# A change to a kernel

A Trainium2 kernel in raw Bass. Each change is traced through the code before it is run; then its result is given, and at the end why.

## The inputs

From the reference program:

~~~python
kernel_name = 'mk_adaln_d1_jaxref_r8_b23a58'
~~~

The reference program's inputs, by name, type and shape:

~~~text
L0_attn_x: float32 [2, 2048, 128]
L0_attn_Wi: float32 [384, 128]
L0_attn_conv_w: float32 [192, 1, 4]
L0_attn_conv_b: float32 [192]
L0_attn_Wg: float32 [384, 192]
L0_attn_bg: float32 [384]
L0_attn_forget_base: float32 [192]
L0_attn_Wo: float32 [128, 192]
L0_ffn_centroids: float32 [8, 128]
L0_ffn_ln_g: float32 [8, 128]
L0_ffn_ln_b: float32 [8, 128]
L0_ffn_w1: float32 [8, 128, 512]
L0_ffn_b1: float32 [8, 512]
L0_ffn_w2: float32 [8, 512, 128]
L0_ffn_b2: float32 [8, 128]
L0_c: float32 [2, 128]
L0_wmod: float32 [128, 768]
~~~

## The kernel

This version passes the check below. Parts that the changes do not touch are left out, as marked.

~~~python
from contextlib import ExitStack
import concourse.bass as bass
from concourse import mybir
ALU = mybir.AluOpType
ACT = mybir.ActivationFunctionType
AX = mybir.AxisListType
F32 = mybir.dt.float32
BF16 = mybir.dt.bfloat16
I32 = mybir.dt.int32
U32 = mybir.dt.uint32
P = 128
EPS = 1e-5
CONV_B, BG_F, BG_I, FORGET, CONV_W, LN_G, LN_B, COND, CENT, B1, SMALL = 0, 3, 6, 9, 12, 24, 32, 40, 42, 50, 82
def ge(eng, sem, value):
    if isinstance(value, int) and value <= 0:
        return
    eng.wait_ge(sem, value)
def ge_apart(eng, sem, value, passed):
    ge(eng, sem, value)
    if not isinstance(value, int):
        eng.sem_inc(passed, 1)
def adaln_block_kernel(nc, x_d, WiT_d, WgT_d, WoT_d, small_d, w1_d, w2_d, b2_d, wmod_d, out_d):
    B, T, D = x_d.shape
    HID = WgT_d.shape[0]
    E, _, F = w1_d.shape
    TC = 256
    NC = T // TC
    NJ = TC // P
    NI = B * NJ
    NT = B * T // P
    HH = HID - P
    FJ = F // P
    G = 3
    NP = NT + E - 1
    RING = 6
    HALF = RING // 2
    PAY = 2 * D + 4
    REG = B * T + P
    NM = 4 * G
    assert B == 2 and HH == 64 and D == P and T % TC == 0 and (NP - 3) % RING == 0
    ctx = ExitStack()
    with ctx:
        def sb(name, shape, dt=F32):
            return ctx.enter_context(nc.sbuf_tensor(name, shape, dt))
        def ps(name):
            return ctx.enter_context(nc.psum_tensor(name, [P, 512], F32))
        def sem(name):
            return ctx.enter_context(nc.semaphore(name))
        rows_d = nc.dram_tensor("rows_d", [E * REG + (E - 1) * P, PAY], F32, kind="Internal").ap()
        WiT = sb("WiT", [P, 2 * HID])
        WgA = sb("WgA", [P, 2 * HID])
        WgH = sb("WgH", [P, 2 * HID])
# ... lines 53 to 56 left out
        WoHg = sb("WoHg", [P, D])
        small = sb("small", [P, SMALL])
        wmod = sb("wmod", [P, 6 * D])
        w1 = sb("w1", [P, E * F])
        b2B = sb("b2B", [P, E * D])
        ident = sb("ident", [P, P])
        below = sb("below", [P, P], BF16)
        ones = sb("ones", [P, P], BF16)
# ... lines 65 to 71 left out
        silu = sb("silu", [P, B])
        siluB = sb("siluB", [P, B, P])
        modT = sb("modT", [P, 4])
        modB = sb("modB", [P, B, 4, D])
        gaB, sbB, cbB, gbB = (modB[:, :, n, :] for n in range(4))
        gbdiff = sb("gbdiff", [P, D])
        mtmp = sb("mtmp", [P, 2, 2, B, D])
        decay = sb("decay", [P, 5, G])
        bgh = sb("bgh", [P, 2 * G])
        xs = sb("xs", [P, NC, NI, D])
        up = sb("up", [P, G, 3 + T])
        uc = sb("uc", [P, 3, G, TC])
        gg = sb("gg", [P, G, T])
        n1 = sb("n1", [P, NI, D])
        hT = sb("hT", [P, B, TC])
        st = sb("st", [P, 3, NI, 6])
        mv = sb("mv", [P, 3, NI, 2])
        ve = sb("ve", [P, 3, NI])
        rs = sb("rs", [P, 3, NI])
        tf = sb("tf", [P, G, TC])
        ti = sb("ti", [P, G, TC])
        av = sb("av", [P, G, TC])
        bt = sb("bt", [P, G, TC])
        vx = sb("vx", [P, G, TC])
        hh = sb("hh", [P, G, TC])
        hc = sb("hc", [P, G])
        gh = sb("gh", [P, G, TC])
        h2 = sb("h2", [P, NI, D])
        h2T = sb("h2T", [P, NI, P])
        pay = sb("pay", [P, 2, NI, PAY])
        am = sb("am", [P, NI])
        oh = sb("oh", [P, 2, NI, E])
        em = sb("em", [P, NI])
        O = sb("O", [P, B, NC * NJ, E], BF16)
        w2 = up[:, :, :].rearrange("p g t -> p (g t)")[:, 0:E * F]
        base = sb("base", [P, E])
        place = sb("place", [P, NI * E])
# ... lines 109 to 116 left out
        eoi = sb("eoi", [P, NP], I32)
        rowi = sb("rowi", [P, NP], I32)
        pg = sb("pg", [P, RING, PAY])
        six = sb("six", [P, RING], U32)
        og = sb("og", [P, RING, D])
        gs = sb("gs", [P, 2, D])
        t1 = sb("t1", [P, 2, D])
        xT = sb("xT", [P, P])[:, :]
        ta = sb("ta", [P, 2])
        al = sb("al", [P, 2])
        w1c = sb("w1c", [P, 2, F])
        hTs = sb("hTs", [P, 2, F])
        psT = [ps("psT0"), ps("psT1")]
        psM = [ps(f"psM{g}") for g in range(G)]
        psA = ps("psA")
        psO = [ps("psO0"), ps("psO1")]
        psH, psY = [[psM[0], psM[1]], [psM[2], psA]], [psO[0], psO[1]]
        s_small, s_wmod, s_wi, s_wg, s_wo = sem("small_in"), sem("wmod_in"), sem("wi_in"), sem("wg_in"), sem("wo_in")
        s_x = [sem(f"x{c}_in") for c in range(NC)]
        s_ew, s_out = sem("experts_in"), sem("out_written")
        s_id0, s_const, s_zero, s_iota = sem("ident_zeroed"), sem("ident"), sem("zeroed"), sem("iotas")
        s_modB, s_gab = sem("modB_copied"), sem("gates_bounded")
        s_cond, s_silu, s_siluB, s_mod, s_modev = sem("cond_tanh"), sem("silu"), sem("siluB"), sem("mod_mm"), sem("mod_copied")
        s_prep, s_dexp, s_decay, s_wog, s_wgd = sem("prep"), sem("decay_exp"), sem("decay"), sem("wo_gated"), sem("wg_diag")
        s_st = [sem(f"ln{n}_stats") for n in range(3)]
        s_mv = [sem(f"ln{n}_mean_var") for n in range(3)]
        s_ve = [sem(f"ln{n}_var_eps") for n in range(3)]
        s_rs = [sem(f"ln{n}_rstd") for n in range(3)]
        s_n1, s_xt, s_hT = sem("n1"), sem("x_turned"), sem("hT")
        s_mm, s_ev = sem("proj_mm"), sem("proj_read")
        s_up, s_conv, s_a, s_sq, s_y, s_beta = sem("u_copied"), sem("conv"), sem("alpha"), sem("alpha_sq"), sem("one_less_sq"), sem("beta")
        s_v, s_xin, s_scan, s_carry, s_g = sem("gated_beta"), sem("rec_in"), sem("scan"), sem("carry"), sem("gelu_h")
        s_rank, s_place, s_dest, s_ids = sem("ranks_mm"), sem("place_steps"), sem("destinations"), sem("token_numbers")
        s_op, s_x1, s_n2, s_h2m, s_h2 = sem("wo_mm"), sem("x1"), sem("n2"), sem("h2_scaled"), sem("h2")
        s_rm, s_r, s_xn = sem("gb_h2"), sem("resid"), sem("xn")
        s_h2p, s_h2T, s_aff, s_am, s_ar = sem("h2_turned"), sem("h2T"), sem("aff_mm"), sem("aff_max"), sem("aff_read")
        s_rt, s_O, s_row = sem("route_steps"), sem("onehot"), [sem(f"rows_written{h}") for h in range(2)]
        s_dummy, s_free = sem("empty_pages_written"), sem("free_rows")
# ... lines 155 to 158 left out
        s_sct = [sem(f"scattered{q}") for q in range(RING)]
        s_pt, s_pxT, s_p1, s_p2 = sem("page_turned"), sem("page_xT"), sem("page_mm1"), sem("page_mm2")
        s_w1c = [sem("page_w1_act"), sem("page_w1_dve")]
        s_h = [sem("page_h_act"), sem("page_h_dve")]
        s_al, s_t1 = [sem(f"page_alpha{h}") for h in range(2)], [sem(f"page_y{h}") for h in range(2)]
        s_ta, s_gs, s_t2, s_o = sem("page_tanh"), sem("page_gate"), sem("page_yg"), sem("page_out")
        ORDER = ("u0", "u1", "u2", "gate0", "forget0", "gate1", "forget1", "gate2", "forget2", "input0", "input1",
                 "input2")
        INS, GATES = ("u0", "u1", "u2", "gate0", "gate1", "gate2"), ("forget0", "forget1", "forget2", "input0", "input1", "input2")
        def nth_in(c, k):
            return k if c == 0 else NM * c - 6 + ORDER.index(INS[k])
        def nth_gate(c, k):
            return NM * c + 6 + (ORDER.index(GATES[k]) if c + 1 < NC else k)
        def tm(s):
            return bass.ds(s * TC, TC)
        def table(eng, tab, k, n, top):
            return nc.values_load_multi_w_load_instructions(
                tab[0:1, bass.ds(k, n)], engines=[eng.engine], min_val=0, max_val=top,
                skip_runtime_bounds_check_because="the counts that the tables are made of add up to the tokens")[1]
        def experts(eng, k, n):
            return table(eng, eoi, k, n, E - 1)
        def bc(ap, n):
            return ap.unsqueeze(1).to_broadcast([P, n, ap.shape[-1]])
        block = ctx.enter_context(nc.Block())
        @block.sync
        def _(sp):
            sp.dma_start(small[:, :], small_d).then_inc(s_small, 16)
            sp.dma_start(wmod[:, :], wmod_d).then_inc(s_wmod, 16)
            def load_x(c):
                for b in range(B):
                    sp.dma_start(xs[:, c, b * NJ:(b + 1) * NJ, :],
                                 x_d[b, c * TC:(c + 1) * TC, :].rearrange("(j p) d -> p j d", p=P)).then_inc(s_x[c], 16)
            load_x(0)
            sp.dma_start(WiT[:, :], WiT_d).then_inc(s_wi, 16)
# ... lines 193 to 210 left out
            for e in range(E // 2):
                sp.dma_start(rows_d[bass.ds(free[e], P), :], empty[:, :]).then_inc(s_dummy, 16)
            def fetch(k, q, row):
                sp.dma_start(pg[:, q, :], rows_d[bass.ds(row, P), :]).then_inc(s_gat[q], 16)
            sp.wait_ge(s_dummy, 16 * (2 * E - 1))
            for h in range(2):
# ... lines 217 to 229 left out
            for k in range(first, NP):
                sp.wait_ge(s_o, k - RING + 1)
                sp.wait_ge(s_six, k - RING + 1)
                fetch(k, k % RING, starts[k - first])
        @block.tensor
        def _(pe):
            pe.wait_ge(s_wmod, 16)
            pe.wait_ge(s_silu, 2)
            for n in range(2):
                mm = pe.matmul(psA[:, 2 * n:2 * n + 2], wmod[:, n * D:(n + 1) * D], silu[:, :], start=True, stop=True)
            mm.then_inc(s_mod, 1)
            pe.wait_ge(s_siluB, B)
            for b in range(B):
                pe.matmul(psO[b][:, :], siluB[:, b, :], wmod[:, 2 * D:6 * D], start=True, stop=True).then_inc(s_mod, 1)
            def turn_x(c):
                for b in range(B):
                    ge(pe, s_h2T, 2 * (c - 5) + b + 1)
                    ge(pe, s_n1, NI * c + NJ * (b + 1))
                    for j in range(NJ):
                        mm = pe.transpose(psT[b][:, j * P:(j + 1) * P], n1[:, b * NJ + j, :], ident[:, :])
                    mm.then_inc(s_xt, 1)
            def project(n, parts):
                ge(pe, s_ev, n - G + 1)
                for out, lhsT, rhs, start, stop in parts:
                    mm = pe.matmul(out, lhsT, rhs, start=start, stop=stop, skip_group_check=True)
                mm.then_inc(s_mm, 1)
            def project_in(c, k):
                n = nth_in(c, k)
                ring = psM[n % G]
                ch = HID * (1 - k // 3)
                g = k % 3
                if g < 2:
                    project(n, [(ring[:, 0:TC], WiT[:, ch:ch + P], hT[:, g, :], True, True)])
                else:
                    project(n, [(ring[b * HH:(b + 1) * HH, 0:TC], WiT[:, ch + P:ch + HID], hT[:, b, :], True, True)
                                for b in range(B)])
            def project_gate(c, k):
                n = nth_gate(c, k)
                ring = psM[n % G]
                o = HID * (k // 3)
                g = k % 3
                if g < 2:
                    half = slice(g * HH, (g + 1) * HH)
                    project(n, [(ring[:, 0:TC], WgA[:, o:o + P], uc[:, c % 3, g, :], True, False),
                                (ring[:, 0:TC], WgH[half, o:o + P], uc[half, c % 3, 2, :], False, True)])
                else:
                    project(n, [(ring[:, 0:TC], WgD[:, k // 3, :], uc[:, c % 3, 2, :], True, False)]
                            + [(ring[b * HH:(b + 1) * HH, 0:TC], WgA[:, o + P:o + HID], uc[:, c % 3, b, :], False, True)
                               for b in range(B)])
            def project_out(c):
                ge(pe, s_g, c + 1)
                ge(pe, s_x1, 2 * c)
                for b in range(B):
                    half = slice(b * HH, (b + 1) * HH)
                    for j in range(NJ):
                        out = psO[b][:, j * D:(j + 1) * D]
                        pe.matmul(out, gh[:, b, j * P:(j + 1) * P], WoAg[:, b, :], start=True, stop=False)
                        mm = pe.matmul(out, gh[half, 2, j * P:(j + 1) * P], WoHg[half, :], start=False, stop=True)
                    mm.then_inc(s_op, 1)
            def turn_h2(c):
                for b in range(B):
                    ge(pe, s_h2, 2 * c + b + 1)
                    ge(pe, s_hT, 2 * min(c + 4, NC - 1) + b + 1)
                    for j in range(NJ):
                        mm = pe.transpose(psT[b][:, j * P:(j + 1) * P], h2[:, b * NJ + j, :], ident[:, :])
                    mm.then_inc(s_h2p, 1)
            def affinities(c):
                ge(pe, s_ar, c)
                ge(pe, s_place, 4 * (c - 1) + 2)
                for b in range(B):
                    ge(pe, s_h2T, 2 * c + b + 1)
                    for j in range(NJ):
                        i = b * NJ + j
                        mm = pe.matmul(psA[:, i * E:(i + 1) * E], h2T[:, i, :], small[:, CENT:CENT + E],
                                       start=True, stop=True)
                mm.then_inc(s_aff, 1)
            def ranks(c):
                ge(pe, s_O, 2 * c + 2)
                ge(pe, s_place, 4 * c)
                ge(pe, s_ar, c + 1)
                onehot = lambda i: O[:, i // NJ, c * NJ + i % NJ, :]
                for i in range(NI + 1):
                    out = psA[:, (NI + i) * E:(NI + i + 1) * E]
                    for n in range(i):
                        mm = pe.matmul(out, ones[:, :], onehot(n), start=(n == 0), stop=(n == NI - 1))
                    if i < NI:
                        mm = pe.matmul(out, below[:, :], onehot(i), start=(i == 0), stop=True)
                mm.then_inc(s_rank, 1)
            pe.wait_ge(s_const, 1)
            for s in range(-2, NC + 1):
# ... lines 320 to 324 left out
                for name in ORDER:
                    if name in INS and 0 <= s + 1 < NC:
                        ge(pe, s_hT, 2 * (s + 1) + 2)
                        project_in(s + 1, INS.index(name))
                    if name in GATES and 0 <= s < NC:
# ... lines 330 to 341 left out
                if s + 2 < NC:
                    turn_x(s + 2)
                if 0 <= s - 2 < NC:
                    turn_h2(s - 2)
            affinities(NC - 2)
            ranks(NC - 2)
            turn_h2(NC - 1)
            affinities(NC - 1)
            ranks(NC - 1)
            def turn_page(k, q, lap):
                pe.wait_ge(s_gat[q], 16 * (lap + 1))
                ge(pe, s_pxT, k)
                pe.transpose(psT[0][:, 0:P], pg[:, q, 0:D], ident[:, :]).then_inc(s_pt, 1)
            def up_page(k, q):
                pe.wait_ge(s_pxT, k + 1)
                for half in range(2):
                    pe.wait_ge(s_w1c[half], k + 1)
                    for j in range(FJ // 2):
                        f = (half * FJ // 2 + j) * P
                        mm = pe.matmul(psH[q % 2][half][:, j * P:(j + 1) * P], w1c[:, q % 2, f:f + P], xT, start=True,
                                       stop=True)
                    mm.then_inc(s_p1, 1)
            def down_page(k, q, lap, e):
                ge(pe, s_t1[q % 2], HALF * lap + q // 2)
                for j in range(FJ):
                    if j % (FJ // 2) == 0:
                        pe.wait_ge(s_h[2 * j // FJ], k + 1)
                    mm = pe.matmul(psY[q % 2][:, 0:D], hTs[:, q % 2, j * P:(j + 1) * P],
                                   w2[:, bass.ds(e * F + j * D, D)], start=(j == 0), stop=(j == FJ - 1))
                mm.then_inc(s_p2, 1)
            turn_page(0, 0, 0)
            up_page(0, 0)
            turn_page(1, 1, 0)
            def page(k, q, lap, es):
                if not isinstance(k, int) or k + 1 < NP:
                    up_page(k + 1, q + 1)
                if not isinstance(k, int) or k + 2 < NP:
                    turn_page(k + 2, (q + 2) % RING, lap + (q + 2) // RING)
                down_page(k, q, lap, es[q])
# ... lines 381 to 388 left out
                    page(lap * RING + q, q, lap, es)
            es = experts(pe, NP // RING * RING, NP % RING)
            for k in range(NP // RING * RING, NP):
                page(k, k % RING, k // RING, es)
        @block.scalar
        def _(act):
            act.wait_ge(s_small, 16)
            act.activation(silu[:, :], small[:, COND:COND + B], ACT.Tanh, scale=0.5).then_inc(s_cond, 1)
            act.wait_ge(s_prep, 3)
            act.activation(decay[:, 1, :], decay[:, 0, :], ACT.Exp).then_inc(s_dexp, 1)
            def scale_hT(c):
                for b in range(B):
                    ge(act, s_xt, 2 * c + b + 1)
                    if c:
                        ge(act, s_mm, nth_in(c - 1, 5) + 1)
                    act.activation(hT[:, b, :], psT[b][:, 0:TC], ACT.Identity, bias=modT[:, b:b + 1],
                                   scale=modT[:, 2 + b:3 + b]).then_inc(s_hT, 1)
            def read_in(c, k):
                n = nth_in(c, k)
                g = k % 3
                ge(act, s_mm, n + 1)
                if k < 3:
                    act.activation(up[:, g, bass.ds(c * TC + 3, TC)], psM[n % G][:, 0:TC], ACT.Copy).then_inc(s_up, 1)
                    if g == 0:
                        ge(act, s_xin, c - 2)
                    act.activation(uc[:, c % 3, g, :], psM[n % G][:, 0:TC], ACT.Identity,
                                   bias=small[:, CONV_B + g:CONV_B + g + 1],
                                   scale=small[:, CONV_W + 9 + g:CONV_W + 10 + g]).then_inc(s_ev, 1)
                else:
                    act.activation(gg[:, g, tm(c)], psM[n % G][:, 0:TC], ACT.Gelu).then_inc(s_ev, 1)
            def read_gate(c, k):
                n = nth_gate(c, k)
                ge(act, s_mm, n + 1)
                if k == 3:
                    ge(act, s_v, c)
                act.activation((tf, ti)[k // 3][:, k % 3, :], psM[n % G][:, 0:TC], ACT.Tanh,
                               bias=bgh[:, k:k + 1], scale=0.5).then_inc(s_ev, 1)
            def alpha(c):
                ge(act, s_scan, 3 * c)
                for g in range(G):
                    ge(act, s_ev, nth_gate(c, g) + 1)
                    act.activation(av[:, g, :], tf[:, g, :], ACT.Exp, bias=decay[:, 4, g:g + 1],
                                   scale=decay[:, 4, g:g + 1]).then_inc(s_a, 1)
                ge(act, s_a, 3 * c + 3)
                act.activation(tf[:, :, :], av[:, :, :], ACT.Square).then_inc(s_sq, 1)
            def beta(c):
                ge(act, s_y, c + 1)
                act.activation(bt[:, :, :], bt[:, :, :], ACT.Sqrt, bias=epsc[:, :]).then_inc(s_beta, 1)
            def copy_h2T(c):
                for b in range(B):
                    ge(act, s_h2p, 2 * c + b + 1)
                    ge(act, s_aff, c)
                    act.activation(h2T[:, b * NJ:(b + 1) * NJ, :].rearrange("p j t -> p (j t)"), psT[b][:, 0:TC],
                                   ACT.Copy).then_inc(s_h2T, 1)
            for s in range(-2, NC + 2):
                if s == -1:
                    act.wait_ge(s_zero, 1)
                if s == 0:
                    act.wait_ge(s_prep, 5)
                for name in ORDER:
                    if name in INS and 0 <= s + 1 < NC:
                        read_in(s + 1, INS.index(name))
                    if name in GATES and 0 <= s < NC:
                        read_gate(s, GATES.index(name))
                if 0 <= s < NC:
                    if s == 0:
                        act.wait_ge(s_decay, 8)
                        act.wait_ge(s_iota, 1)
                    alpha(s)
                if s + 2 < NC:
                    if s < -1:
                        act.wait_ge(s_modev, 2)
                    scale_hT(s + 2)
                if s == -1:
                    for b in range(B):
                        act.wait_ge(s_mod, 2 + b)
                        act.activation(modB[:, b, :, :].rearrange("p n d -> p (n d)"), psO[b][:, :],
                                       ACT.Copy).then_inc(s_modB, 1)
                if 0 <= s < NC:
                    beta(s)
                if s >= 2:
                    copy_h2T(s - 2)
            def scale_page(k, q, e):
                if not isinstance(k, int) or k >= 2:
                    act.wait_ge(s_p1, 2 * k - 3)
                act.activation(w1c[:, q % 2, 0:F // 2], w1[:, bass.ds(e * F, F // 2)], ACT.Copy).then_inc(s_w1c[0], 1)
                act.wait_ge(s_pt, k + 1)
                ge(act, s_p1, 2 * k)
                act.activation(xT, psT[0][:, 0:P], ACT.Identity, bias=small[:, bass.ds(LN_B + e, 1)],
                               scale=small[:, bass.ds(LN_G + e, 1)]).then_inc(s_pxT, 1)
            def page(k, q, lap, es):
                act.wait_ge(s_p1, 2 * k + 1)
                ge(act, s_p2, k - 1)
                for j in range(FJ // 2):
                    h = act.activation(hTs[:, q % 2, j * P:(j + 1) * P], psH[q % 2][0][:, j * P:(j + 1) * P], ACT.Relu,
                                       bias=small[:, bass.ds(es[q] * FJ + (B1 + j), 1)])
                h.then_inc(s_h[0], 1)
                if not isinstance(k, int) or k + 2 < NP:
                    scale_page(k + 2, q, es[q + 2])
                act.wait_ge(s_gat[q], 16 * (lap + 1))
                ge(act, s_al[q % 2], HALF * lap + q // 2)
                act.activation(ta[:, q % 2:q % 2 + 1], pg[:, q, 2 * D:2 * D + 1], ACT.Tanh, scale=0.5).then_inc(s_ta, 1)
            act.wait_ge(s_free, 1)
            free = table(act, freei, E // 2, E // 2, E * REG - P)
            for e in range(E // 2):
                act.dma_start(rows_d[bass.ds(free[e], P), :], empty[:, :]).then_inc(s_dummy, 16)
            act.wait_ge(s_tabs, 1)
            es = experts(act, 0, RING + 2)
# ... lines 497 to 509 left out
        def _(dve):
            v = dve
            steps = [0]
            def prep(ins):
                ins.then_inc(s_prep, 1)
                steps[0] += 1
                v.wait_ge(s_prep, steps[0])
            v.wait_ge(s_small, 16)
            prep(v.tensor_scalar(decay[:, 0, :], small[:, FORGET:FORGET + G], -1.0, None, ALU.mult))
            prep(v.tensor_tensor(decay[:, 3, :], small[:, FORGET:FORGET + G], decay[:, 0, :], ALU.max))
            prep(v.tensor_scalar(decay[:, 0, :], decay[:, 3, :], -1.0, None, ALU.mult))
            prep(v.tensor_scalar(bgh[:, :], small[:, BG_F:BG_F + 2 * G], 0.5, None, ALU.mult))
            prep(v.tensor_scalar(decay[:, 3, :], small[:, FORGET:FORGET + G], 0.0, -4.0, ALU.max, ALU.mult))
            v.wait_ge(s_cond, 1)
            v.scalar_tensor_tensor(out=silu[:, :], in0=silu[:, :], scalar=1.0, in1=small[:, COND:COND + B],
                                   op0=ALU.add, op1=ALU.mult).then_inc(s_silu, 1)
            v.wait_ge(s_silu, 1)
# ... lines 527 to 529 left out
            for b in range(B):
                v.tensor_scalar(siluB[:, b, :], zeros[:, :], 0.0, silu[:, b:b + 1], ALU.mult,
                                ALU.add).then_inc(s_siluB, 1)
            v.wait_ge(s_mod, 1)
            v.tensor_copy(modT[:, 0:2], psA[:, 0:2]).then_inc(s_modev, 1)
            v.tensor_scalar(modT[:, 2:4], psA[:, 2:4], 1.0, None, ALU.add).then_inc(s_modev, 1)
            def ln_stats(n, c, tile):
                for i in range(NI):
                    v.bn_stats(st[:, n, i, :], tile(i)).then_inc(s_st[n], 1)
                ge_apart(v, s_st[n], NI * c + NI, s_passed[0])
                for i in range(NI):
                    v.bn_aggr(mv[:, n, i, :], st[:, n, i, :]).then_inc(s_mv[n], 1)
            def ln_out(n, c, tile, out, done):
                ge(v, s_rs[n], c + 1)
                for i in range(NI):
                    v.tensor_scalar(out(i), tile(i), mv[:, n, i, 0:1], rs[:, n, i:i + 1], ALU.subtract,
                                    ALU.mult).then_inc(done, 1)
            def conv_ready(c):
                ge(v, s_ev, nth_in(c, 2) + 1)
                ge(v, s_up, 3 * c + 3)
            def conv_tap(c, n):
                for g in range(G):
                    ge(v, s_conv, 9 * c + 3 * n + g - 5)
                    w = CONV_W + 3 * (3 - n) + g
                    v.scalar_tensor_tensor(out=uc[:, c % 3, g, :], in0=up[:, g, bass.ds(c * TC + 3 - n, TC)],
                                           scalar=small[:, w:w + 1], in1=uc[:, c % 3, g, :], op0=ALU.mult,
                                           op1=ALU.add).then_inc(s_conv, 1)
            def residual(c):
                for b in range(B):
                    ge(v, s_op, 2 * c + b + 1)
                    xb = xs[:, c, b * NJ:(b + 1) * NJ, :].rearrange("p j d -> p (j d)")
                    v.tensor_tensor(xb, xb, psO[b][:, 0:NJ * D], ALU.add).then_inc(s_x1, 1)
                v.wait_ge(s_x1, 2 * c + 2)
            def modulated(c):
                ge(v, s_h2p, 2 * c)
                ge(v, s_rm, 2 * c)
                ge(v, s_xn, NI * c)
                ln_out(1, c, lambda i: xs[:, c, i, :], lambda i: h2[:, i, :], s_n2)
            def shift(c):
                for b in range(B):
                    ge(v, s_h2m, 2 * c + b + 1)
                    hb = h2[:, b * NJ:(b + 1) * NJ, :]
                    v.tensor_tensor(hb, hb, bc(sbB[:, b, :], NJ), ALU.add).then_inc(s_h2, 1)
                v.wait_ge(s_h2, 2 * c + 2)
            def rows(c):
                ge(v, s_row[c % 2], 16 * NI * (c // 2))
                ln_out(2, c, lambda i: h2[:, i, :], lambda i: pay[:, c % 2, i, 0:D], s_xn)
                for b in range(B):
                    ge(v, s_rm, 2 * c + b + 1)
                    rb = pay[:, c % 2, b * NJ:(b + 1) * NJ, D:2 * D]
                    v.tensor_tensor(rb, rb, xs[:, c, b * NJ:(b + 1) * NJ, :], ALU.add).then_inc(s_r, 1)
            def gate_input(c):
                ge(v, s_beta, c + 1)
                v.scalar_tensor_tensor(out=vx[:, :, :], in0=ti[:, :, :], scalar=1.0, in1=bt[:, :, :],
                                       op0=ALU.add, op1=ALU.mult).then_inc(s_v, 1)
            def scan(c, g):
                if g == 0:
                    ge(v, s_xin, c + 1)
                    ge(v, s_g, c)
                    ge(v, s_carry, c)
                v.tensor_tensor_scan(hh[:, g, :], av[:, g, :], vx[:, g, :], hc[:, g:g + 1] if c else 0.0, ALU.mult,
                                     ALU.add).then_inc(s_scan, 1)
            def carry(c):
                ge(v, s_scan, 3 * c + 3)
                v.tensor_copy(hc[:, :], hh[:, :, TC - 1]).then_inc(s_carry, 1)
            aff = psA[:, 0:NI * E].rearrange("p (i e) -> p i e", e=E)
            def largest(c):
                ge(v, s_aff, c + 1)
                v.tensor_reduce(am[:, :], aff, AX.X, ALU.max).then_inc(s_am, 1)
            def equals(c):
                ge(v, s_am, c + 1)
                v.tensor_tensor(oh[:, 0, :, :], aff, am[:, :].unsqueeze(2).to_broadcast([P, NI, E]),
                                ALU.is_equal).then_inc(s_ar, 1)
                ge(v, s_row[c % 2], 16 * NI * (c // 2))
                v.tensor_copy(pay[:, c % 2, :, 2 * D], am[:, :]).then_inc(s_rt, 1)
            def numbers(c):
                ge(v, s_ar, c + 1)
                v.tensor_tensor(oh[:, 1, :, :], oh[:, 0, :, :], bc(iotaE[:, :], NI), ALU.mult).then_inc(s_rt, 1)
            def first(c):
                ge(v, s_rt, 3 * c + 2)
                v.tensor_reduce(em[:, :], oh[:, 1, :, :], AX.X, ALU.min).then_inc(s_rt, 1)
            def onehot(c):
                ge(v, s_rt, 3 * c + 3)
                for b in range(B):
                    v.tensor_tensor(O[:, b, bass.ds(c * NJ, NJ), :], bc(iotaE[:, :], NJ),
                                    em[:, b * NJ:(b + 1) * NJ].unsqueeze(2).to_broadcast([P, NJ, E]),
                                    ALU.is_equal).then_inc(s_O, 1)
            def gates_of_modulation():
                v.wait_ge(s_gab, 11)
                prep(v.tensor_tensor(gbdiff[:, :], gbB[:, 1, :], gbB[:, 0, :], ALU.subtract))
                v.wait_ge(s_wo, 48)
                v.scalar_tensor_tensor(out=WoAg[:, :, :], in0=gaB[:, :, :], scalar=0.5, in1=bc(WoA[:, :], B),
                                       op0=ALU.mult, op1=ALU.mult).then_inc(s_wog, 1)
                for b in range(B):
                    half = slice(b * HH, (b + 1) * HH)
                    v.scalar_tensor_tensor(out=WoHg[half, :], in0=WoH[half, :], scalar=0.5, in1=gaB[half, b, :],
                                           op0=ALU.mult, op1=ALU.mult).then_inc(s_wog, 1)
            def split_weights():
                v.wait_ge(s_wg, 48)
                v.wait_ge(s_zero, 1)
                for n in range(2):
                    o = HID * n + P
                    for b in range(B):
                        half = slice(b * HH, (b + 1) * HH)
                        v.tensor_copy(WgD[half, n, half], WgH[half, o:o + HH]).then_inc(s_wgd, 1)
# ... lines 635 to 651 left out
            def places(c):
# ... lines 653 to 656 left out
                v.wait_ge(s_place, 4 * c + 1)
                v.tensor_tensor(base[:, :], base[:, :], psA[:, 2 * NI * E:(2 * NI + 1) * E], ALU.add).then_inc(s_place, 1)
                by_t = place[:, :].rearrange("p (b j e) -> p b j e", b=B, e=E)
                v.tensor_tensor(by_t, by_t, O[:, :, bass.ds(c * NJ, NJ), :], ALU.mult).then_inc(s_place, 1)
                v.wait_ge(s_place, 4 * c + 3)
                v.tensor_reduce(placef[:, :], by_e(place[:, :]), AX.X, ALU.add).then_inc(s_place, 1)
# ... lines 663 to 738 left out
            def tab(ins):
                ins.then_inc(s_tab, 1)
                tb[0] += 1
                v.wait_ge(s_tab, tb[0])
# ... lines 743 to 752 left out
            tab(v.tensor_reduce(eof[:, 0, :], ends[:, :, :], AX.X, ALU.add))
            v.tensor_scalar(eoi[:, :], eof[:, 0, :], float(E - 1), None, ALU.min).then_inc(s_tabs, 1)
            tab(v.tensor_scalar(wide, pages, -float(P), float(REG), ALU.mult, ALU.add))
            tab(v.tensor_tensor(endw[:, :, :], ends[:, :, :], wide.unsqueeze(1).to_broadcast([P, NP, E]), ALU.mult))
# ... lines 757 to 759 left out
            def relu_h(k, q, e):
                v.wait_ge(s_p1, 2 * k + 2)
                ge(v, s_p2, k - 1)
                for j in range(FJ // 2, FJ):
                    n = j - FJ // 2
                    h = v.tensor_scalar(hTs[:, q % 2, j * P:(j + 1) * P], psH[q % 2][1][:, n * P:(n + 1) * P],
                                        small[:, bass.ds(e * FJ + (B1 + j), 1)], 0.0, ALU.add, ALU.max)
                h.then_inc(s_h[1], 1)
            def copy_w1(k, q, e):
                ge(v, s_p1, 2 * k - 2)
                v.tensor_copy(w1c[:, q % 2, F // 2:F], w1[:, bass.ds(e * F + F // 2, F // 2)]).then_inc(s_w1c[1], 1)
            def page(k, q, lap, es):
                if not isinstance(k, int) or k + 1 < NP:
                    relu_h(k + 1, q + 1, es[q + 1])
                if not isinstance(k, int) or k + 2 < NP:
                    copy_w1(k + 2, q, es[q + 2])
                two = q % 2
                v.wait_ge(s_gat[q], 16 * (lap + 1))
                v.scalar_tensor_tensor(out=gs[:, two, :], in0=gbdiff[:, :], scalar=pg[:, q, 2 * D + 2:2 * D + 3],
                                       in1=gbB[:, 0, :], op0=ALU.mult, op1=ALU.add).then_inc(s_gs, 1)
                v.wait_ge(s_ta, k + 1)
                v.tensor_scalar(al[:, two:two + 1], ta[:, two:two + 1], 1.0, 0.5, ALU.add, ALU.mult).then_inc(s_al[two], 1)
                e = es[q]
                v.wait_ge(s_p2, k + 1)
                v.tensor_tensor(t1[:, two, :], psY[two][:, 0:D], b2B[:, bass.ds(e * D, D)], ALU.add).then_inc(s_t1[two], 1)
                v.wait_ge(s_t1[two], HALF * lap + q // 2 + 1)
                v.wait_ge(s_gs, k + 1)
                v.wait_ge(s_al[two], HALF * lap + q // 2 + 1)
                v.scalar_tensor_tensor(out=t1[:, two, :], in0=t1[:, two, :], scalar=al[:, two:two + 1],
                                       in1=gs[:, two, :], op0=ALU.mult, op1=ALU.mult).then_inc(s_t2, 1)
                v.wait_ge(s_t2, k + 1)
                ge(v, s_sct[q], 16 * lap)
                v.tensor_tensor(og[:, q, :], t1[:, two, :], pg[:, q, D:2 * D], ALU.add).then_inc(s_o, 1)
            v.wait_ge(s_tabs, 1)
            v.wait_ge(s_ew, 48)
# ... lines 795 to 808 left out
        def _(pool):
            g = pool
            g.memset(ident[:, :], 0.0).then_inc(s_id0, 1)
            g.memset(below[:, :], 1.0)
            g.memset(up[:, :, 0:3], 0.0)
# ... lines 814 to 821 left out
            def rstd(n, c):
                ge_apart(g, s_mv[n], NI * c + NI, s_passed[1])
                g.tensor_scalar(ve[:, n, :], mv[:, n, :, 1], EPS, None, ALU.add).then_inc(s_ve[n], 1)
                ge(g, s_ve[n], c + 1)
                g.tensor_tensor(rs[:, n, :], ve[:, n, :], mhalf[:, :], ALU.pow).then_inc(s_rs[n], 1)
            def bound_gates():
                done = [0]
                def step(ins):
                    ins.then_inc(s_gab, 1)
                    done[0] += 1
                    g.wait_ge(s_gab, done[0])
# ... lines 833 to 841 left out
            def modulate(c):
                for b in range(B):
                    ge(g, s_n2, NI * c + NJ * (b + 1))
                    hb = h2[:, b * NJ:(b + 1) * NJ, :]
                    g.tensor_tensor(hb, hb, bc(cbB[:, b, :], NJ), ALU.mult).then_inc(s_h2m, 1)
            def gate_h2(c):
                rstd(2, c)
                ge(g, s_row[c % 2], 16 * NI * (c // 2))
                for b in range(B):
                    ge(g, s_h2, 2 * c + b + 1)
                    g.tensor_tensor(pay[:, c % 2, b * NJ:(b + 1) * NJ, D:2 * D], h2[:, b * NJ:(b + 1) * NJ, :],
                                    bc(gbB[:, b, :], NJ), ALU.mult).then_inc(s_rm, 1)
                    g.iota(pay[:, c % 2, b * NJ:(b + 1) * NJ, 2 * D + 1], pattern=[[P, NJ]], base=b * T + c * TC,
                           channel_multiplier=1, allow_small_or_imprecise_dtypes=True).then_inc(s_ids, 1)
            def dispatch(c, tiles):
                ge(g, s_ids, 2 * c + 2)
                ge(g, s_xn, NI * c + NI)
                ge(g, s_r, 2 * c + 2)
                ge(g, s_rt, 3 * c + 1)
                ge(g, s_dest, c + 1)
                for i in tiles:
                    g.indirect_dma_start(out=rows_d, out_offset=bass.IndirectOffsetOnAxis(
                        ap=placei[:, c % 2, i:i + 1], axis=0), in_=pay[:, c % 2, i, :], in_offset=None).then_inc(s_row[c % 2], 16)
            def one_less_square(c):
                ge(g, s_sq, c + 1)
                ge(g, s_v, c)
                g.tensor_scalar(bt[:, :, :], tf[:, :, :], -1.0, 1.0, ALU.mult, ALU.add).then_inc(s_y, 1)
            def rec_input(c):
                ge(g, s_v, c + 1)
                g.tensor_tensor(vx[:, :, :], vx[:, :, :], uc[:, c % 3, :, :], ALU.mult).then_inc(s_xin, 1)
            def gated(c):
                ge(g, s_scan, 3 * c + 3)
                ge(g, s_op, 2 * c)
                g.tensor_tensor(gh[:, :, :], gg[:, :, tm(c)], hh[:, :, :], ALU.mult).then_inc(s_g, 1)
            rstd(0, 0)
            g.wait_ge(s_zero, 1)
            g.affine_select(out=below[:, :], in_=below[:, :], compare_op=ALU.is_gt, fill=0.0, base=0,
                            pattern=[[1, P]], channel_multiplier=-1)
            g.memset(pay[:, :, :, 2 * D + 3], 0.0)
            for b in range(B):
                g.memset(pay[:, :, b * NJ:(b + 1) * NJ, 2 * D + 2], float(b))
            g.memset(empty[:, 0:2 * D + 1], 0.0)
            g.memset(empty[:, 2 * D + 2:PAY], 0.0)
            g.memset(empty[:, 2 * D + 1:2 * D + 2], float(2 * B * T))
            g.iota(iotaE[:, :], pattern=[[1, E]], base=-E, channel_multiplier=0, allow_small_or_imprecise_dtypes=True)
            g.iota(iotaP[:, :], pattern=[[1, NP]], base=0, channel_multiplier=0, allow_small_or_imprecise_dtypes=True)
            g.iota(base[:, :], pattern=[[REG, E]], base=0, channel_multiplier=0, allow_small_or_imprecise_dtypes=True)
            g.memset(onesf[:, :], 1.0).then_inc(s_iota, 1)
            for s in range(-1, NC + 1):
# ... lines 891 to 918 left out
            def scatter(k, q, lap):
                ge_apart(g, s_gat[q], 16 * (lap + 1), s_passed[1])
                ge_apart(g, s_sct[q], 16 * lap, s_passed[1])
                g.tensor_copy(six[:, q:q + 1], pg[:, q, 2 * D + 1:2 * D + 2]).then_inc(s_six, 1)
                g.wait_ge(s_six, k + 1)
                ge_apart(g, s_o, k + 1, s_passed[1])
                g.indirect_dma_start(out=out_d, out_offset=bass.IndirectOffsetOnAxis(ap=six[:, q:q + 1], axis=0),
                                     in_=og[:, q, :], in_offset=None, bounds_check=B * T - 1,
                                     oob_is_err=False).then_inc(s_sct[q], 16)
# ... lines 928 to 936 left out
def kernel(**inputs):
# ... lines 938 to 941 left out
    def groups(v):
        return _np.stack([v[:P], v[:P], _np.concatenate([v[P:], v[P:]])], axis=1)
    H = a["L0_attn_Wg"].shape[1]
    bg = a["L0_attn_bg"]
    cw = a["L0_attn_conv_w"][:, 0, :]
    small = _np.concatenate(
        [groups(a["L0_attn_conv_b"]), groups(bg[:H]), groups(bg[H:]), groups(a["L0_attn_forget_base"])]
        + [groups(cw[:, k]) for k in range(cw.shape[1])]
        + [a["L0_ffn_ln_g"].T, a["L0_ffn_ln_b"].T, a["L0_c"].T, a["L0_ffn_centroids"].T, a["L0_ffn_b1"].reshape(-1, P).T], axis=1)
# ... lines 951 to 957 left out
    args = [nc.dram_tensor(n, v.shape, mybir.dt.from_np(v.dtype), kind="ExternalInput").ap() for n, v in arrays.items()]
    shape = a["L0_attn_x"].shape
    out = nc.dram_tensor("out", (shape[0] * shape[1], shape[2]), F32, kind="ExternalOutput").ap()
# ... lines 961 to 964 left out
~~~

## The check

Each version is built for the chip and then run in the instruction-level simulator with its race detector on. The run must end, and the outputs must be finite and agree with the reference within bounds. A version can fail by a data race, a semaphore race, a deadlock, NaN or inf, wrong values, a read of memory that it has not written, or a refusal by the build. The simulator fills memory that was never written with NaN and refuses most reads of bytes that still belong to an earlier tile. The race detector takes semaphore waits and drains, with what follows from them, as order. Queue order serves between TensorE's matmuls and transposes, except in the row-tile case below; on another engine it does not order a compute instruction's write after an earlier compute instruction's read, whatever the distance. It also counts as data races, when nothing orders them, two engines on one PSUM bank and 32-partition quadrant, reads included; two matmuls from different row tiles of one tiling mode into one bank and quadrant; and two Pool instructions in which different Q7 cores both read or both write the same 16 partitions, the cores being counted from each operand's start partition. A wait on an engine's compute instruction covers its earlier compute instructions. Most reads of SBUF or PSUM bytes last written under another tensor's name are refused, padding included.

## Change 1, to the kernel above

~~~diff
--- before.py
+++ after.py
@@ -37,6 +37,7 @@
     PAY = 2 * D + 4
     REG = B * T + P
     NM = 4 * G
+    BANKS = 5
     assert B == 2 and HH == 64 and D == P and T % TC == 0 and (NP - 3) % RING == 0
     ctx = ExitStack()
     with ctx:
@@ -126,11 +127,11 @@
         al = sb("al", [P, 2])
         w1c = sb("w1c", [P, 2, F])
         hTs = sb("hTs", [P, 2, F])
-        psT = [ps("psT0"), ps("psT1")]
-        psM = [ps(f"psM{g}") for g in range(G)]
+        psT = ps("psT")
+        psM = [ps(f"psM{n}") for n in range(BANKS)]
         psA = ps("psA")
-        psO = [ps("psO0"), ps("psO1")]
-        psH, psY = [[psM[0], psM[1]], [psM[2], psA]], [psO[0], psO[1]]
+        psO = ps("psO")
+        psH, psY = [[psM[0], psM[1]], [psM[2], psM[3]]], [psM[4], psO]
         s_small, s_wmod, s_wi, s_wg, s_wo = sem("small_in"), sem("wmod_in"), sem("wi_in"), sem("wg_in"), sem("wo_in")
         s_x = [sem(f"x{c}_in") for c in range(NC)]
         s_ew, s_out = sem("experts_in"), sem("out_written")
@@ -239,23 +240,25 @@
                 mm = pe.matmul(psA[:, 2 * n:2 * n + 2], wmod[:, n * D:(n + 1) * D], silu[:, :], start=True, stop=True)
             mm.then_inc(s_mod, 1)
             pe.wait_ge(s_siluB, B)
-            for b in range(B):
-                pe.matmul(psO[b][:, :], siluB[:, b, :], wmod[:, 2 * D:6 * D], start=True, stop=True).then_inc(s_mod, 1)
+            for b, bank in enumerate((psO, psA)):
+                if b:
+                    pe.wait_ge(s_modev, 2)
+                pe.matmul(bank[:, :], siluB[:, b, :], wmod[:, 2 * D:6 * D], start=True, stop=True).then_inc(s_mod, 1)
             def turn_x(c):
                 for b in range(B):
-                    ge(pe, s_h2T, 2 * (c - 5) + b + 1)
+                    ge(pe, s_h2T, c - 4)
                     ge(pe, s_n1, NI * c + NJ * (b + 1))
                     for j in range(NJ):
-                        mm = pe.transpose(psT[b][:, j * P:(j + 1) * P], n1[:, b * NJ + j, :], ident[:, :])
+                        mm = pe.transpose(psT[:, (b * NJ + j) * P:(b * NJ + j + 1) * P], n1[:, b * NJ + j, :], ident[:, :])
                     mm.then_inc(s_xt, 1)
             def project(n, parts):
-                ge(pe, s_ev, n - G + 1)
+                ge(pe, s_ev, n - BANKS + 1)
                 for out, lhsT, rhs, start, stop in parts:
                     mm = pe.matmul(out, lhsT, rhs, start=start, stop=stop, skip_group_check=True)
                 mm.then_inc(s_mm, 1)
             def project_in(c, k):
                 n = nth_in(c, k)
-                ring = psM[n % G]
+                ring = psM[n % BANKS]
                 ch = HID * (1 - k // 3)
                 g = k % 3
                 if g < 2:
@@ -265,7 +268,7 @@
                                 for b in range(B)])
             def project_gate(c, k):
                 n = nth_gate(c, k)
-                ring = psM[n % G]
+                ring = psM[n % BANKS]
                 o = HID * (k // 3)
                 g = k % 3
                 if g < 2:
@@ -278,26 +281,26 @@
                                for b in range(B)])
             def project_out(c):
                 ge(pe, s_g, c + 1)
-                ge(pe, s_x1, 2 * c)
+                ge(pe, s_x1, c)
                 for b in range(B):
                     half = slice(b * HH, (b + 1) * HH)
                     for j in range(NJ):
-                        out = psO[b][:, j * D:(j + 1) * D]
+                        out = psO[:, (b * NJ + j) * D:(b * NJ + j + 1) * D]
                         pe.matmul(out, gh[:, b, j * P:(j + 1) * P], WoAg[:, b, :], start=True, stop=False)
                         mm = pe.matmul(out, gh[half, 2, j * P:(j + 1) * P], WoHg[half, :], start=False, stop=True)
-                    mm.then_inc(s_op, 1)
+                mm.then_inc(s_op, 1)
             def turn_h2(c):
                 for b in range(B):
                     ge(pe, s_h2, 2 * c + b + 1)
-                    ge(pe, s_hT, 2 * min(c + 4, NC - 1) + b + 1)
+                    ge(pe, s_hT, 2 * min(c + 4, NC - 1) + 2)
                     for j in range(NJ):
-                        mm = pe.transpose(psT[b][:, j * P:(j + 1) * P], h2[:, b * NJ + j, :], ident[:, :])
+                        mm = pe.transpose(psT[:, (b * NJ + j) * P:(b * NJ + j + 1) * P], h2[:, b * NJ + j, :], ident[:, :])
                     mm.then_inc(s_h2p, 1)
             def affinities(c):
                 ge(pe, s_ar, c)
                 ge(pe, s_place, 4 * (c - 1) + 2)
                 for b in range(B):
-                    ge(pe, s_h2T, 2 * c + b + 1)
+                    ge(pe, s_h2T, c + 1)
                     for j in range(NJ):
                         i = b * NJ + j
                         mm = pe.matmul(psA[:, i * E:(i + 1) * E], h2T[:, i, :], small[:, CENT:CENT + E],
@@ -351,7 +354,7 @@
             def turn_page(k, q, lap):
                 pe.wait_ge(s_gat[q], 16 * (lap + 1))
                 ge(pe, s_pxT, k)
-                pe.transpose(psT[0][:, 0:P], pg[:, q, 0:D], ident[:, :]).then_inc(s_pt, 1)
+                pe.transpose(psT[:, 0:P], pg[:, q, 0:D], ident[:, :]).then_inc(s_pt, 1)
             def up_page(k, q):
                 pe.wait_ge(s_pxT, k + 1)
                 for half in range(2):
@@ -398,30 +401,30 @@
             act.activation(decay[:, 1, :], decay[:, 0, :], ACT.Exp).then_inc(s_dexp, 1)
             def scale_hT(c):
                 for b in range(B):
-                    ge(act, s_xt, 2 * c + b + 1)
+                    ge(act, s_xt, 2 * c + 2)
                     if c:
                         ge(act, s_mm, nth_in(c - 1, 5) + 1)
-                    act.activation(hT[:, b, :], psT[b][:, 0:TC], ACT.Identity, bias=modT[:, b:b + 1],
+                    act.activation(hT[:, b, :], psT[:, b * TC:(b + 1) * TC], ACT.Identity, bias=modT[:, b:b + 1],
                                    scale=modT[:, 2 + b:3 + b]).then_inc(s_hT, 1)
             def read_in(c, k):
                 n = nth_in(c, k)
                 g = k % 3
                 ge(act, s_mm, n + 1)
                 if k < 3:
-                    act.activation(up[:, g, bass.ds(c * TC + 3, TC)], psM[n % G][:, 0:TC], ACT.Copy).then_inc(s_up, 1)
+                    act.activation(up[:, g, bass.ds(c * TC + 3, TC)], psM[n % BANKS][:, 0:TC], ACT.Copy).then_inc(s_up, 1)
                     if g == 0:
                         ge(act, s_xin, c - 2)
-                    act.activation(uc[:, c % 3, g, :], psM[n % G][:, 0:TC], ACT.Identity,
+                    act.activation(uc[:, c % 3, g, :], psM[n % BANKS][:, 0:TC], ACT.Identity,
                                    bias=small[:, CONV_B + g:CONV_B + g + 1],
                                    scale=small[:, CONV_W + 9 + g:CONV_W + 10 + g]).then_inc(s_ev, 1)
                 else:
-                    act.activation(gg[:, g, tm(c)], psM[n % G][:, 0:TC], ACT.Gelu).then_inc(s_ev, 1)
+                    act.activation(gg[:, g, tm(c)], psM[n % BANKS][:, 0:TC], ACT.Gelu).then_inc(s_ev, 1)
             def read_gate(c, k):
                 n = nth_gate(c, k)
                 ge(act, s_mm, n + 1)
                 if k == 3:
                     ge(act, s_v, c)
-                act.activation((tf, ti)[k // 3][:, k % 3, :], psM[n % G][:, 0:TC], ACT.Tanh,
+                act.activation((tf, ti)[k // 3][:, k % 3, :], psM[n % BANKS][:, 0:TC], ACT.Tanh,
                                bias=bgh[:, k:k + 1], scale=0.5).then_inc(s_ev, 1)
             def alpha(c):
                 ge(act, s_scan, 3 * c)
@@ -435,11 +438,9 @@
                 ge(act, s_y, c + 1)
                 act.activation(bt[:, :, :], bt[:, :, :], ACT.Sqrt, bias=epsc[:, :]).then_inc(s_beta, 1)
             def copy_h2T(c):
-                for b in range(B):
-                    ge(act, s_h2p, 2 * c + b + 1)
-                    ge(act, s_aff, c)
-                    act.activation(h2T[:, b * NJ:(b + 1) * NJ, :].rearrange("p j t -> p (j t)"), psT[b][:, 0:TC],
-                                   ACT.Copy).then_inc(s_h2T, 1)
+                ge(act, s_h2p, 2 * c + 2)
+                ge(act, s_aff, c)
+                act.activation(h2T[:, :, :].rearrange("p i t -> p (i t)"), psT[:, :], ACT.Copy).then_inc(s_h2T, 1)
             for s in range(-2, NC + 2):
                 if s == -1:
                     act.wait_ge(s_zero, 1)
@@ -462,7 +463,7 @@
                 if s == -1:
                     for b in range(B):
                         act.wait_ge(s_mod, 2 + b)
-                        act.activation(modB[:, b, :, :].rearrange("p n d -> p (n d)"), psO[b][:, :],
+                        act.activation(modB[:, b, :, :].rearrange("p n d -> p (n d)"), (psO, psA)[b][:, :],
                                        ACT.Copy).then_inc(s_modB, 1)
                 if 0 <= s < NC:
                     beta(s)
@@ -474,7 +475,7 @@
                 act.activation(w1c[:, q % 2, 0:F // 2], w1[:, bass.ds(e * F, F // 2)], ACT.Copy).then_inc(s_w1c[0], 1)
                 act.wait_ge(s_pt, k + 1)
                 ge(act, s_p1, 2 * k)
-                act.activation(xT, psT[0][:, 0:P], ACT.Identity, bias=small[:, bass.ds(LN_B + e, 1)],
+                act.activation(xT, psT[:, 0:P], ACT.Identity, bias=small[:, bass.ds(LN_B + e, 1)],
                                scale=small[:, bass.ds(LN_G + e, 1)]).then_inc(s_pxT, 1)
             def page(k, q, lap, es):
                 act.wait_ge(s_p1, 2 * k + 1)
@@ -555,11 +556,10 @@
                                            scalar=small[:, w:w + 1], in1=uc[:, c % 3, g, :], op0=ALU.mult,
                                            op1=ALU.add).then_inc(s_conv, 1)
             def residual(c):
-                for b in range(B):
-                    ge(v, s_op, 2 * c + b + 1)
-                    xb = xs[:, c, b * NJ:(b + 1) * NJ, :].rearrange("p j d -> p (j d)")
-                    v.tensor_tensor(xb, xb, psO[b][:, 0:NJ * D], ALU.add).then_inc(s_x1, 1)
-                v.wait_ge(s_x1, 2 * c + 2)
+                ge(v, s_op, c + 1)
+                xc = xs[:, c, :, :].rearrange("p i d -> p (i d)")
+                v.tensor_tensor(xc, xc, psO[:, :], ALU.add).then_inc(s_x1, 1)
+                v.wait_ge(s_x1, c + 1)
             def modulated(c):
                 ge(v, s_h2p, 2 * c)
                 ge(v, s_rm, 2 * c)
@@ -871,7 +871,7 @@
                 g.tensor_tensor(vx[:, :, :], vx[:, :, :], uc[:, c % 3, :, :], ALU.mult).then_inc(s_xin, 1)
             def gated(c):
                 ge(g, s_scan, 3 * c + 3)
-                ge(g, s_op, 2 * c)
+                ge(g, s_op, c)
                 g.tensor_tensor(gh[:, :, :], gg[:, :, tm(c)], hh[:, :, :], ALU.mult).then_inc(s_g, 1)
             rstd(0, 0)
             g.wait_ge(s_zero, 1)
~~~

### Trace

1. The diff, in order:
   - `BANKS = 5` is added.
   - PSUM becomes `psT`, five `psM`, `psA` and `psO`. `psH` takes psM0 to psM3, and `psY` takes psM4 and `psO`.
   - The second modulation matmul moves to `psA` behind a wait on `s_modev`.
   - `turn_x`, `turn_h2` and `turn_page` write the single `psT`.
   - The projection ring goes from 3 to 5 banks.
   - `project_out` uses one bank and increments `s_op` once per chunk.
   - The `s_h2T`, `s_x1` and `s_op` waits are rescaled.
   - The `scale_hT`, `read_in`, `read_gate`, `copy_h2T`, the modB copy, `scale_page`, `residual` and `gated` follow.

2. PSUM space. The banks are 1 + 5 + 1 + 1 = 8, each `[P, 512]` fp32 or 2 KiB. The Trainium skill's PSUM page gives 8 banks per partition, so the space is exactly filled. The names are distinct.

3. Modulation. PE writes `psA[:, 0:4]` and `s_mod` becomes 1. It then writes `psO`, giving 2. It waits `s_modev` 2, writes all of `psA`, and gives 3. Could this wait close a cycle? DVE reaches its two `s_modev` increments after `s_silu`, the siluB writes and `v.wait_ge(s_mod, 1)`, all available by then. Both DVE reads of `psA` are complete at 2, so the bank is free. ACT reads `(psO, psA)[b]` after `s_mod` 2 and 3.

4. Next writers of those banks. `affinities(0)` writes `psA` after `s_h2T >= 1`. That is an ACT instruction later than the modB copies, and a wait on it covers them. `project_out(0)` writes `psO` after `s_g` 1, which descends from scan and from `alpha(0)`, an ACT instruction at s=0, after the copy at s=-1. Both are ordered.

5. `psT`, first trips. `turn_x(0)` makes `s_xt` 2. Both `scale_hT(0)` reads wait 2, so PE is not writing the bank while ACT reads it. Before `turn_x(1)` at s=-1, PE waits `s_hT` 2 for `project_in(0, ..)`, hence both reads have ended. In general `turn_x(c)` follows a wait for `s_hT` 2c.

6. `psT`, middle trip at s=4. `turn_x(6)` waits `s_h2T >= 2`, so `copy_h2T(1)` has ended; that was the content of the last `turn_h2(1)` at s=3. `turn_h2(2)` then waits `s_hT >= 2*6 + 2 = 14`, both halves of chunk 6. ACT issues `scale_hT(6)` before `copy_h2T(2)`, and PE has already issued both halves of `turn_x(6)`, so no circle forms. `copy_h2T` waits `s_h2p` 2c+2, the count of two increments per chunk that is retained.

7. `psT`, last trips. `turn_h2(NC-1)` clamps to `s_hT` 2*NC. Its predecessor's `copy_h2T(NC-2)` is awaited by `affinities(NC-2)`, with `s_h2T >= NC-1`. Then `affinities(NC-1)` waits NC, so `turn_page(0, ..)` finds the bank read out. The intermediate affinity calls are in omitted lines 330 to 341 and are not guessed.

8. `copy_h2T` shape. `psT[:, :]` has 512 columns and `h2T` has NI*P = 4*128 = 512. Its destination is guarded by `s_aff >= c`. The affinities wait `c+1` for the single increment, so both batch halves have arrived.

9. Projection ring. For n=5, PE waits `s_ev >= 1`, so item 0 in psM0 has been read. For n=17, it waits 13, covering item 12 in psM2. The ACT reads use `n % BANKS` everywhere. In `read_in` the two reads of an input bank end with the `s_ev` one. Could PE's longer lead expose an SBUF overwrite? `hT` is rewritten after `nth_in(c-1,5)+1` matmuls. `uc[:, c % 3]` is rewritten after `s_xin >= c-2`, which needs `s_v` of chunk c-3 and so its last gate reads. Neither relied on the ring depth.

10. Output projection counts. `project_out(c)` waits `s_x1 >= c`, `residual(c)` waits `s_op >= c+1` and gives one `s_x1`, and its own wait is `c+1`. `gated(c)` waits `s_op >= c`, so `gh` of c-1 has been consumed. `xc` is 4*128 columns against `psO`'s 512, with one PSUM input, which is legal for VectorE.

11. Output projection bits. Four groups share `psO` in disjoint 128-column slices. Each is `start=True` then `stop=True`, closed before the next start. A cleared bit for a finished group leaves its data intact, so values hold.

12. Row tiles in `psO`. `gh[half, 2, ..]` is partitions 0:64 for b=0 and 64:128 for b=1. They formerly wrote psO0 and psO1; now they share a bank and all four quadrants. Are the two row tiles ever unseparated? The issue order is full, low, full, low, full, high, full, high. Every low-to-high pair has a K=128 matmul between, of another tiling mode. Full followed by half into one address, and half followed by full in one bank, are separated by queue order. The check exempts only row tiles of one mode from queue order. The order low, full, high then follows by chaining. A detector that compares the pair alone, without the chain, would report it, since no semaphore lies between. Across chunks, high of c and low of c+1 are separated by `s_x1`. This is the riskiest access.

13. Pages. `up_page(0)` writes psM0 and psM1 after `s_pxT` 1, an ACT instruction behind every ring read. psM2 and psM3 are covered likewise, and psM4 as `psY[0]` as well. `psY[1] = psO` was last read by `residual(NC-1)`. `down_page` waits `s_h[1]`, a later DVE instruction. Reuse guards for `psH` (`s_h` before each `down_page`) and for `psY` (`s_t1`) concern disjoint banks as formerly, with psM3 replacing `psA`.

14. Weighing. Counts, spaces and bank hand-overs close. The open point is step 12: the low and high row tiles in `psO`, closed by the full-array matmul at the start of each group. The forecast is a pass, with a data race as the alternative if that matmul is not taken as order.

Verdict before the run: it passes the check (chance of passing: 62 in 100).

### Result

The version failed with a data race.

~~~text
PsumBankConflict: PSUM bank conflict (core 0): PE WRITE(psO) and the earlier PE WRITE(psO) both use PSUM bank 7, partitions 0-31, and nothing orders them: the earlier instruction is PE instruction #72 and engine PE is only synchronized with PE instructions through #56. PSUM collision: two Tensor Engine matmuls from different row tiles (stationary operands at SBUF partitions 0 and 64, tiling mode 64x128) write the same PSUM bank quadrant (partitions 0-127 and 0-127) without ordering. The PE array runs different row tiles of one tiling mode concurrently; on trn2 this is NRT error 1004 (PSUM_COLLISION) at 4 or more fp32 columns per matmul and silently wrong sums at 1-2 columns.
Prior Instruction I-428 :  PE Matmult out=[dt.float32@psO_set+128:[[512, 128], [1, 128]]] in=[dt.float32@WoHg_set:[[128, 64], [1, 128]], dt.float32@gh_set+640:[[768, 64], [1, 128]]] start_tensor_calc=False stop_tensor_calc=True tile_size=(64, 128) tile_position=(0, 0) 
Current Instruction I-430 :  PE Matmult out=[dt.float32@psO_set+256:[[512, 128], [1, 128]]] in=[dt.float32@WoHg_set+8192:[[128, 64], [1, 128]], dt.float32@gh_set+49664:[[768, 64], [1, 128]]] start_tensor_calc=False stop_tensor_calc=True tile_size=(64, 128) tile_position=(64, 0) 
~~~

## Trying a fix

Step 12 named this pair: I-428 (rows 0-63, tile position (0, 0)) and I-430 (tile position (64, 0)), both 64x128, in bank 7. Queue order through the full-array matmul is not enough. A completion wait before the second batch's matmuls supplies the order while keeping one shared `psO`.

~~~diff
--- before.py
+++ after.py
@@ -151,4 +151,5 @@
         s_op, s_x1, s_n2, s_h2m, s_h2 = sem("wo_mm"), sem("x1"), sem("n2"), sem("h2_scaled"), sem("h2")
         s_rm, s_r, s_xn = sem("gb_h2"), sem("resid"), sem("xn")
+        s_oplow = sem("wo_low_rows")
         s_h2p, s_h2T, s_aff, s_am, s_ar = sem("h2_turned"), sem("h2T"), sem("aff_mm"), sem("aff_max"), sem("aff_read")
         s_rt, s_O, s_row = sem("route_steps"), sem("onehot"), [sem(f"rows_written{h}") for h in range(2)]
@@ -285,8 +286,12 @@
                 for b in range(B):
                     half = slice(b * HH, (b + 1) * HH)
+                    if b:
+                        pe.wait_ge(s_oplow, c + 1)
                     for j in range(NJ):
                         out = psO[:, (b * NJ + j) * D:(b * NJ + j + 1) * D]
                         pe.matmul(out, gh[:, b, j * P:(j + 1) * P], WoAg[:, b, :], start=True, stop=False)
                         mm = pe.matmul(out, gh[half, 2, j * P:(j + 1) * P], WoHg[half, :], start=False, stop=True)
+                    if b == 0:
+                        mm.then_inc(s_oplow, 1)
                 mm.then_inc(s_op, 1)
             def turn_h2(c):
~~~

The last low-row matmul of chunk c raises `s_oplow` to c+1, and PE waits for that before any high-row matmul, so both low writes are complete. The next chunk's low rows already follow `s_x1`. The increment precedes its wait in PE's queue, so no circle forms, and `s_op` keeps its counts. One more semaphore is used. The remaining risk is a second fault hidden behind this one, most likely in a hand-over in left-out lines. Chance of passing: 88 in 100.

The patched version passed the check.

The pass confirms that the wait on `s_oplow` closes the reported pair and that no second fault stood behind it in the simulator; the patched version was not run on a chip. The patch cures the fault and keeps the shared bank. It gives up a little freedom: the full-array matmul of b=1, j=0 is held too. A wait directly before that group's `WoHg[half, :]` matmul would also order the two row tiles.

## Why change 1 failed

The deciding rule is in the check's text and in the message: queue order serves between TensorE's matmuls and transposes, except across row tiles of one tiling mode. It goes by PSUM bank and quadrant, so the disjoint columns do not help. Before the change, `out = psO[b][:, j * D:(j + 1) * D]` kept each row tile in a bank of its own.

The PSUM page of the Trainium skill gives error 1004 for unordered row tiles of one mode at 4 or more fp32 columns. Whether the full-array matmul between them prevents the overlap on a chip is not settled by these runs.

The trace in hindsight. Step 12 found the right bank, tiles and issue order, then closed the question wrongly: "The order low, full, high then follows by chaining." No rule supplied that chain, since a path by queue alone carries no semaphore. The step itself noted that "no semaphore lies between", and step 14 still ranked the pass first. The patched version supplies what was missing, a completion wait between the two row tiles.

Step 13 is loose on `psO` as `psY[1]`. At j=0, `down_page` waits only `s_h[0]`, an ACT semaphore. The DVE order for page 1 comes from earlier waits on PE: the `s_w1c[1]` wait in `up_page(0, 0)`, and also the `s_h[1]` wait at j = FJ // 2 in `down_page` of page 0. The conclusion there stands.

To carry over. When a change merges PSUM banks, list the operand start partitions of every matmul that writes the merged bank. Where two row tiles of one tiling mode write the same bank and quadrant, they need a semaphore wait or a drain between them, or else separate banks or quadrants. Under this check a full-array matmul in between does not count.
